# A change to a kernel

A Trainium2 kernel in raw Bass. Each change is traced through the code before it is run; then its result is given, and at the end why.

## The inputs

From the reference program:

~~~python
kernel_name = 'mk_prb_d4_jaxref_r8_6595e9'
~~~

The reference program's inputs, by name, type and shape:

~~~text
L0_attn_z: float32 [8, 256, 128]
L0_attn_wq: float32 [128, 64]
L0_attn_wk: float32 [128, 64]
L0_attn_wv: float32 [128, 64]
L0_attn_fcq_w: float32 [64, 1024]
L0_attn_fcq_b: float32 [1024]
L0_attn_fck_w: float32 [64, 1024]
L0_attn_fck_b: float32 [1024]
L0_attn_fcv_w: float32 [64, 1024]
L0_attn_fcv_b: float32 [1024]
L0_attn_fco_w: float32 [1024, 128]
L0_attn_fco_b: float32 [128]
L0_ffn_ln_g: float32 [128]
L0_ffn_ln_b: float32 [128]
L0_ffn_w_qkv_l: float32 [128, 1536]
L0_ffn_w_out_l: float32 [512, 128]
L0_ffn_null_q: float32 [128]
L0_ffn_rt_q: float32 [1, 128]
L0_ffn_rt_kv: float32 [1, 128]
L0_ffn_rms_g: float32 [128]
L0_ffn_w_q_h: float32 [128, 512]
L0_ffn_w_kv_h: float32 [128, 8, 128]
L0_ffn_null_kv: float32 [2, 8, 64]
L0_ffn_w_out_h: float32 [512, 128]
L1_attn_Wq: float32 [256, 128]
L1_attn_Wk: float32 [256, 128]
L1_attn_Wv: float32 [1024, 128]
L1_attn_Wk_enc: float32 [256, 128]
L1_attn_Wv_enc: float32 [1024, 128]
L1_attn_Wout: float32 [128, 1024]
L1_ffn_w_router: float32 [8, 128]
L1_ffn_w1: float32 [8, 128, 176]
L1_ffn_w2: float32 [8, 176, 128]
L1_ffn_w3: float32 [8, 128, 176]
L2_attn_w_qkv: float32 [384, 128]
L2_attn_w_proj: float32 [128, 128]
L2_attn_b_proj: float32 [128]
L2_ffn_Wr: float32 [128, 8]
L2_ffn_W1: float32 [8, 128, 512]
L2_ffn_W2: float32 [8, 512, 128]
L3_attn_W_in: float32 [512, 128]
L3_attn_conv_w: float32 [256, 1, 4]
L3_attn_conv_b: float32 [256]
L3_attn_W_x: float32 [33, 256]
L3_attn_A_log: float32 [256, 16]
L3_attn_D_param: float32 [256]
L3_attn_W_dt: float32 [256, 1]
L3_attn_b_dt: float32 [256]
L3_attn_W_out: float32 [128, 256]
L3_ffn_qweights: int32 [6, 128, 128]
L3_ffn_scales: float32 [6, 128, 8]
L3_ffn_biases: float32 [6, 128]
L3_ffn_lora_a: float32 [6, 32, 128]
L3_ffn_lora_b: float32 [6, 128, 32]
L3_ffn_ln_gamma: float32 [3, 128]
L3_ffn_ln_beta: float32 [3, 128]
~~~

## The kernel

This version passes the check below. Parts that the changes do not touch are left out, as marked.

~~~python
from contextlib import ExitStack, contextmanager
import numpy as np
import concourse.bass as bass
from concourse import mybir
F32 = mybir.dt.float32
I32 = mybir.dt.int32
BF16 = mybir.dt.bfloat16
ALU = mybir.AluOpType
ACT = mybir.ActivationFunctionType
AXX = mybir.AxisListType.X
BATCH, SEQ, DIM = 8, 256, 128
P = 128
TOKENS = BATCH * SEQ
TILES = TOKENS // P
SUB = SEQ // P
CHUNK = 512
CHUNKS = TOKENS // CHUNK
CT = CHUNK // P
LN_EPS = 1e-5
HEADS = 16
HD = 64
# ... lines 22 to 41 left out
L3_IN, L3_N, L3_CONV = 256, 16, 4
L3_DC = L3_IN // P
L3_R, L3_GROUP, L3_LIN = 32, 16, 6
PART_ROWS = 32
# ... lines 46 to 58 left out
        self.engine, self.sem, self.n = engine, sem, 0
# ... lines 60 to 67 left out
def layer_norm_stage(nc, k, loads=(), first=None):
    with signals(nc, "x_loaded", "weights_loaded", "dve_step", "moments_ready", "rstd_ready", "tile_normed", "group_turned", "group_saved") as s:
        with nc.Block() as block:
            @block.sync
            def _(sp):
                if first is not None:
                    sp.dma_start(k.x[:, :, :], first).then_inc(s.x_loaded, 16)
                    sp.dma_start(k.ident[:, :], k.dram["ident"]).then_inc(s.x_loaded, 16)
# ... lines 76 to 109 left out
            def _(act):
                act.wait_ge(s.moments_ready, 1)
                nc.scalar.activation(k.rstd[:, :], k.rstd[:, :], ACT.Sqrt).then_inc(s.rstd_ready, 1)
                for g in range(CHUNKS):
                    act.wait_ge(s.group_turned, g + 1)
                    nc.scalar.activation(k.xnT[:, CHUNK * g:CHUNK * (g + 1)], bank(k, g % 2)[:, :], ACT.Copy).then_inc(s.group_saved, 1)
def layer0_prepare_stage(nc, k, w):
    with signals(nc, "dve_step", "moments_ready", "factors_ready", "light_normed", "rms_normed", "turned", "saved", "logits_made", "logits_saved", "route_dve", "route_act",
                 "fused_made", "fused_saved", "nullw_made", "act_step", "pool_step", "scaled", "values_turned", "values_saved",
                 "folded", "folded_saved", "bias_made", "bias_summed", "bias_added", "mask_cast", "null_weighted") as s:
        with nc.Block() as block:
            @block.vector
            def _(dve):
# ... lines 123 to 157 left out
                for j in range(2):
                    rows = slice(HD * j, HD * (j + 1))
                    nc.vector.tensor_copy(w.wo_folded[rows, :, :].rearrange("p o e -> p (o e)"),
                                          k.psum_all[rows, (2 - 2 * j) * CHUNK:(4 - 2 * j) * CHUNK]).then_inc(s.folded_saved, 1)
# ... lines 162 to 176 left out
            def _(act):
# ... lines 178 to 195 left out
                nc.scalar.activation(w.null_out[0:8, :], bank(k, 4)[0:8, 0:P], ACT.Copy).then_inc(s.act_step, 1)
                nc.scalar.activation(w.qkbias[:, 0, :], w.qkbias[:, 0, :], ACT.Copy, scale=HD ** -0.5).then_inc(s.act_step, 1)
# ... lines 198 to 266 left out
    before, early, late = [], [[] for _ in range(SEQS * PAIRS + 4)], [[] for _ in range(SEQS * PAIRS + 4)]
# ... lines 268 to 277 left out
def pair_attention_stage(nc, k, b, c, fills=()):
# ... lines 279 to 282 left out
    before, early, late = pair_jobs(ffn)
# ... lines 284 to 305 left out
    with signals(nc, "filled", "x_copied", "job_made", "act_saved_job", "dve_saved_job", "scores_ready", "negmax_ready", "key_max_ready", "probs_ready", "null_args",
# ... lines 307 to 312 left out
        with nc.Block() as block:
            @block.gpsimd
            def _(pool):
                def copy_inputs(q):
                    if q >= 2:
                        wait_made(pool, last_input_job(q - 2))
                    cols = slice(q * SEQ, (q + 1) * SEQ)
                    for i, src in enumerate((c.w.xlT, c.w.xrT) if ffn else (k.xnT,)):
                        nc.gpsimd.tensor_copy(k.xb[:, q % 2, i, :], src[:, cols]).then_inc(s.x_copied, 1)
# ... lines 322 to 333 left out
            def _(pe):
# ... lines 335 to 375 left out
                def turn(u):
                    pe.wait_ge(s.probs_normed, 2 * SUB * (u + 1))
                    for j in range(2):
                        if u >= 1:
                            pe.wait_ge(s.turned_saved, 2 * u - 1 + j)
                        for kt in range(SUB):
                            for t in range(SUB):
                                last = nc.tensor.transpose(k.psum[TA + j][:, SEQ * kt + P * t:SEQ * kt + P * (t + 1)],
                                                           k.probs[:, 2 * (u % PAIR_BUF) + j, t, P * kt:P * (kt + 1)], k.ident[:, :])
                        last.then_inc(s.turned, 1)
# ... lines 386 to 398 left out
                def add_to_output(u):
# ... lines 400 to 404 left out
                    for t in range(SUB):
                        cols = slice(P * t, P * (t + 1))
# ... lines 407 to 431 left out
            def _(act):
# ... lines 433 to 462 left out
                def save_out(u):
                    act.wait_ge(s.values_weighed, u + 1)
                    nc.scalar.activation(k.outT[:, u // PAIRS % 2, u % PAIRS, :], k.psum[OB][:, 0:SEQ], ACT.Copy).then_inc(s.out_saved, 1)
# ... lines 466 to 653 left out
    before = [("straight", 0, 0), ("swapped", 0, 0), ("straight", 0, 1), ("swapped", 0, 1)]
# ... lines 655 to 666 left out
def narrow_attention_stage(nc, k, w):
# ... lines 668 to 671 left out
    before, pre, early, late = narrow_jobs()
# ... lines 673 to 689 left out
    with signals(nc, "rows_sent", "first_loaded", "weights_loaded", "job_made", "job_saved", "query_ready", "sum_ready", "keys_ready", "scores_ready", "max_taken",
# ... lines 691 to 695 left out
        with nc.Block() as block:
# ... lines 697 to 815 left out
            def _(act):
# ... lines 817 to 823 left out
                def save_out(g):
# ... lines 825 to 828 left out
                    nc.scalar.activation(k.outT[:, q % 2, n, :], k.psum[OB][:, 0:SEQ], ACT.Copy).then_inc(s.out_saved, 1)
# ... lines 830 to 837 left out
            def _(dve):
# ... lines 839 to 876 left out
                def maxima(g, half):
# ... lines 878 to 881 left out
                    into = k.row_max[:, q % 2, n // 2, :, :].rearrange("p t (j c) -> p j t c", c=PART_ROWS)[:, 2 * half:2 * half + 2, :, 16 + n % 2]
# ... lines 883 to 915 left out
def taylor_attention_stage(nc, k, w):
# ... lines 917 to 922 left out
    before, slots = taylor_jobs()
# ... lines 924 to 936 left out
    with signals(nc, "rows_sent", "first_loaded", "weights_loaded", "job_made", "act_saved_job", "dve_saved_job", "scores_ready", "squared", "kernel_ready", "weighed", "product_saved", "norm_ready", "recip_ready",
# ... lines 938 to 942 left out
        with nc.Block() as block:
            @block.gpsimd
            def _(pool):
                low, high = slice(0, L1_ENC), slice(L1_ENC, P)
                nc.gpsimd.memset(w.values1[:, :, :, :, HD:V1], 1.0).then_inc(s.background, 1)
                for n, (rows, cols, value) in enumerate(((low, slice(HD, V1), 1.0), (high, slice(V1 + HD, 2 * V1), 1.0), (low, slice(V1, 2 * V1), 0.0),
                                                         (high, slice(0, V1), 0.0))):
                    pool.wait_ge(s.background, n + 1)
                    nc.gpsimd.memset(w.v_enc[rows, :, :, cols], value).then_inc(s.background, 1)
# ... lines 952 to 959 left out
            def _(pe):
                def do(job):
# ... lines 962 to 986 left out
                    else:
                        wait_saved(pe, ("y_turn", q, QUADS - 1))
                        for t in range(SUB):
                            for o in range(PAIRS):
                                last = nc.tensor.matmul(jb[:, P * t:P * (t + 1)], k.outT[:, q % 2, o, P * t:P * (t + 1)], w.w_out[:, o, :],
# ... lines 992 to 1049 left out
            def _(act):
                def do(job):
# ... lines 1052 to 1056 left out
                    if what == "values":
# ... lines 1058 to 1060 left out
                        ins = nc.scalar.activation(w.values1[:, q % 2, t, PAIRS * half:PAIRS * (half + 1), 0:HD], jb[:, :].rearrange("p (h d) -> p h d", d=HD),
                                                   ACT.Copy)
                    elif what == "enc_values":
                        nc.scalar.activation(w.v_enc[0:L1_ENC, q % 2, :, 0:HD], jb[0:L1_ENC, :].rearrange("p (o d) -> p o d", d=HD), ACT.Copy)
                        ins = nc.scalar.activation(w.v_enc[L1_ENC:P, q % 2, :, V1:V1 + HD], jb[L1_ENC:P, :].rearrange("p (o d) -> p o d", d=HD), ACT.Copy)
                    else:
                        if q >= 2 and i == 0:
                            wait_made(act, ("output", q - 2, 0))
                        ins = nc.scalar.activation(k.outT[:, q % 2, 2 * i:2 * i + 2, :].rearrange("p o n -> p (o n)"), jb[:, :], ACT.Copy)
# ... lines 1070 to 1078 left out
                def save_product(g, c):
# ... lines 1080 to 1083 left out
                    nc.scalar.activation(w.product[:, c, :], ob[:, 0:4 * V1], ACT.Copy).then_inc(s.product_saved, 1)
# ... lines 1085 to 1152 left out
def gate_stage(nc, k, w, router, renormalise, zeros=()):
# ... lines 1154 to 1158 left out
    with signals(nc, "logits_made", "centred", "exped", "dve_step", "marked", "counted", "rows_copied") as s:
        with nc.Block() as block:
# ... lines 1161 to 1174 left out
            def _(act):
                act.wait_ge(s.centred, 1)
                nc.scalar.activation(k.gate[:, :, :], k.gate[:, :, :], ACT.Exp).then_inc(s.exped, 1)
                nc.scalar.activation(w.rows[:, :, 0:P], k.xn[:, :, :], ACT.Copy).then_inc(s.rows_copied, 1)
# ... lines 1179 to 1267 left out
def sparse_experts_stage(nc, k, w, gated):
# ... lines 1269 to 1271 left out
    with signals(nc, "loaded_0", "loaded_1", "loaded_2", "padded", "row_turned", "row_saved", "up_made", "silu_ready", "hidden_ready", "hidden_turned",
# ... lines 1273 to 1280 left out
        with nc.Block() as block:
            @block.sync
            def _(sp):
# ... lines 1284 to 1292 left out
                for c in range(CHUNKS):
                    for r in range(2):
                        first = TOKENS * r + CHUNK * c
                        sp.dma_start(w.picked[:, r, CT * c:CT * (c + 1), :], w.found[first:first + CHUNK, :].rearrange("(t p) n -> p t n", p=P))\
                            .then_inc(fetched[c], 16)
            @block.tensor
            def _(pe):
                def turn_row(i):
# ... lines 1301 to 1303 left out
                    nc.tensor.transpose(k.psum[i % 2][:, 0:P], w.ring[:, i // SLOT_CHUNK % CHUNK_RING, i % SLOT_CHUNK, 0:P], k.ident[:, :])\
# ... lines 1305 to 1309 left out
                for i in range(N + 2):
# ... lines 1311 to 1319 left out
                    if 0 <= i - 1 < N:
# ... lines 1321 to 1324 left out
                        for f in range(FC):
                            last = nc.tensor.transpose(k.psum[4 + j % 2][:, P * f:P * (f + 1)], w.hid[:, j % 2, P * f:P * (f + 1)],
                                                       k.ident[:, :])
# ... lines 1328 to 1338 left out
            def _(act):
                def save_row(i):
# ... lines 1341 to 1343 left out
                    nc.scalar.activation(w.row_T[:, i % 2, :], k.psum[i % 2][:, 0:P], ACT.Copy).then_inc(s.row_saved, 1)
                save_row(0)
                for i in range(N + 2):
# ... lines 1347 to 1358 left out
                    if 0 <= i - 2 < N:
# ... lines 1360 to 1363 left out
                        nc.scalar.activation(w.y_rows[:, j % 4, :], k.psum[6 + j % 2][:, 0:P], ACT.Copy).then_inc(s.y_saved, 1)
# ... lines 1365 to 1372 left out
            def _(dve):
                def find_dest(c):
# ... lines 1375 to 1380 left out
                    nc.vector.scalar_tensor_tensor(w.dest[:, tiles], w.flags[:, tiles], float(TOKENS), w.ring[:, c % CHUNK_RING, 0:count, P],
# ... lines 1382 to 1405 left out
                            nc.vector.scalar_tensor_tensor(k.x[:, t, :], w.picked[:, r, t, :], k.gate_top[:, r, t:t + 1], k.x[:, t, :], ALU.mult, ALU.add)\
                                .then_inc(s.x_added, 1)
L3_RING = 4
def ssm_prepare_stage(nc, k, w):
    with signals(nc, "cleared", "x_made", "x_saved", "x_tapped", "z_made", "z_saved", "conv_made", "ssm_ready", "proj_made", "proj_saved", "dt_made",
                 "dt_biased", "dt_folded", "dt_exped", "dt_logged", "decay_exped", "dve_step", "conv_step", "lora_made", "linear_made", "linear_turned",
                 "linear_saved", "b_made", "c_stored") as s:
        def cols(g):
# ... lines 1414 to 1421 stand in the diff
                sp.wait_ge(s.proj_saved, CHUNKS)
                sp.dma_start(k.c_rows, w.projT[L3_N:2 * L3_N, :]).then_inc(s.c_stored, 16)
                sp.wait_ge(s.c_stored, 16)
# ... lines 1425 to 1431 stand in the diff
                def make_x(g):
                    if g >= 2:
                        pe.wait_ge(s.x_tapped, L3_DC * (g - 1))
                    for m in range(L3_DC):
# ... lines 1436 to 1463 stand in the diff
                    last = nc.tensor.matmul(k.psum[4 + l // 4][:, P * (l % 4):P * (l % 4 + 1)], w.lora_b[:, l, :], w.lora_a[:, l, :],
                                            start=True, stop=True)
# ... lines 1466 to 1489 stand in the diff
            @block.scalar
            def _(act):
                def save_x(g):
                    act.wait_ge(s.cleared, 1)
                    for m in range(L3_DC):
                        act.wait_ge(s.x_made, L3_DC * g + m + 1)
                        made = k.psum[2 * (g % 2) + m][:, :]
                        nc.scalar.activation(w.padded[:, m, seqs(g), L3_CONV - 1:], made.rearrange("p (b n) -> p b n", b=2), ACT.Copy).then_inc(s.x_saved, 1)
                        nc.scalar.activation(w.xs[:, m, cols(g)], made, ACT.Copy, scale=w.conv_w[:, m, L3_CONV - 1:L3_CONV]).then_inc(s.x_tapped, 1)
                def silu(g):
                    for m in range(L3_DC):
                        act.wait_ge(s.conv_made, L3_DC * g + m + 1)
# ... lines 1502 to 1509 stand in the diff
                        nc.scalar.activation(w.z[:, m, cols(g)], k.psum[2 * (g % 2) + m][:, :], ACT.Silu).then_inc(s.z_saved, 1)
                def soften(g):
                    for m in range(L3_DC):
                        act.wait_ge(s.dt_folded, L3_DC * g + m + 1)
                        nc.scalar.activation(w.xdt[:, m, cols(g)], w.xdt[:, m, cols(g)], ACT.Exp).then_inc(s.dt_exped, 1)
                    for m in range(L3_DC):
                        act.wait_ge(s.dt_exped, L3_DC * g + m + 1)
                        nc.scalar.activation(w.xdt[:, m, cols(g)], w.xdt[:, m, cols(g)], ACT.Ln, bias=1.0).then_inc(s.dt_logged, 1)
                save_x(0)
                save_x(1)
# ... lines 1520 to 1545 stand in the diff
                def convolve(g):
                    start = conv.n
                    for j in range(L3_CONV - 1):
                        for m in range(L3_DC):
                            if j == 0:
                                dve.wait_ge(s.x_saved, L3_DC * g + m + 1)
                                dve.wait_ge(s.x_tapped, L3_DC * g + m + 1)
                            else:
                                dve.wait_ge(s.conv_step, start + L3_DC * (j - 1) + m + 1)
                            out = w.xs[:, m, cols(g)].rearrange("p (b n) -> p b n", b=2)
                            last = nc.vector.scalar_tensor_tensor(out, w.padded[:, m, seqs(g), j:j + SEQ], w.conv_w[:, m, j:j + 1], out, ALU.mult, ALU.add)
                            if j < L3_CONV - 2:
                                conv.add(last)
                            else:
                                last.then_inc(s.conv_made, 1)
# ... lines 1561 to 1568 stand in the diff
                        nc.vector.scalar_tensor_tensor(w.xdt[:, m, cols(g)], w.dt[:, m, cols(g)], -1.0, w.dt[:, m, cols(g)], ALU.mult, ALU.min)\
                            .then_inc(s.dt_folded, 1)
                def finish_dt(g):
                    for m in range(L3_DC):
                        dve.wait_ge(s.dt_logged, L3_DC * g + m + 1)
                        step.add(nc.vector.scalar_tensor_tensor(w.dt[:, m, cols(g)], w.dt[:, m, cols(g)], 0.0, w.xdt[:, m, cols(g)], ALU.max, ALU.add))
                    step.wait()
                    for m in range(L3_DC):
                        step.add(nc.vector.tensor_tensor(w.xdt[:, m, cols(g)], w.dt[:, m, cols(g)], w.xs[:, m, cols(g)], ALU.mult))
                step.add(nc.vector.tensor_scalar(w.linear[:, :, :], w.codes[:, :, :], 1.0 / 7.5, -1.0, ALU.mult, ALU.add))
                step.wait()
                grouped = w.linear[:, :, :].rearrange("p l (g n) -> p (l g) n", n=L3_GROUP)
# ... lines 1581 to 1587 stand in the diff
                    width = (4, 2)[i]
                    part = w.linear[:, 4 * i:4 * i + width, :].rearrange("p l n -> p (l n)")
# ... lines 1590 to 1606 stand in the diff
    RING, PARTS_RING, C_RING, LATE = 6, 3, 3, 2
    PER_Q = L3_N * L3_DC
    TURN_AT, GATE_AT, OUT_AT, ADD_AT = 10, 6, 5, 18
    with signals(nc, "inputs_turned", "inputs_saved", "parts_scaled", "first_scaled", "parts_turned", "c_loaded_0", "c_loaded_1", "c_loaded_2", "decay_ready", "scanned", "weighted", "summed", "skipped", "y_ready", "out_made", "x_added") as s:
        c_loaded = (s.c_loaded_0, s.c_loaded_1, s.c_loaded_2)
        def acc(q, m):
            return 4 + 2 * (q % 2) + m
        with nc.Block() as block:
            @block.sync
            def _(sp):
                for r in range(STEPS):
                    q, n = r // L3_N, r % L3_N
                    if r >= C_RING:
                        sp.wait_ge(s.weighted, L3_DC * (r - C_RING + 1))
                    sp.dma_start(w.c_all[:, r % C_RING, :], k.c_rows[n, CHUNK * q:CHUNK * (q + 1)].partition_broadcast(P)).then_inc(c_loaded[r % C_RING], 16)
            @block.tensor
            def _(pe):
                def turn_inputs(q):
                    if q >= 2:
                        pe.wait_ge(s.x_added, q - 1)
                    for j in range(CT):
                        for m in range(L3_DC):
                            at = L3_DC * j + m
                            last = nc.tensor.transpose(k.psum[acc(q, at // 4)][:, P * (at % 4):P * (at % 4 + 1)],
                                                       w.xdt[:, m, CHUNK * q + P * j:CHUNK * q + P * (j + 1)], k.ident[:, :])
                    last.then_inc(s.inputs_turned, 1)
                def turn_parts(r):
                    pe.wait_ge(s.parts_scaled, (CT - 1) * (r + 1))
                    pe.wait_ge(s.first_scaled, r + 1)
                    for m in range(L3_DC):
# ... lines 1637 to 1639 left out
                        for j in range(CT):
                            last = nc.tensor.transpose(k.psum[u % PARTS_RING][:, P * j:P * (j + 1)], w.parts[:, r % 2, j, P * m:P * (m + 1)], k.ident[:, :])
                        last.then_inc(s.parts_turned, 1)
                def accumulate(r):
                    q, n = r // L3_N, r % L3_N
                    if n == 0:
                        pe.wait_ge(s.inputs_saved, q + 1)
                    for m in range(L3_DC):
                        u = L3_DC * r + m
                        pe.wait_ge(s.weighted, u + 1)
                        nc.tensor.matmul(k.psum[acc(q, m)][:, :], k.ident[:, :], w.weighted[:, u % RING, :],
                                         start=(n == 0), stop=(n == L3_N - 1)).then_inc(s.summed, 1)
                def project(q):
                    pe.wait_ge(s.y_ready, L3_DC * (q + 1))
                    for j in range(CT):
                        for m in range(L3_DC):
                            last = nc.tensor.matmul(k.psum[acc(q, 0)][:, P * j:P * (j + 1)], w.gated[:, m, P * j:P * (j + 1)], w.w_out[:, m, :],
                                                    start=(m == 0), stop=(m == L3_DC - 1))
                    last.then_inc(s.out_made, 1)
                turn_inputs(0)
                for r in range(STEPS):
                    q, n = r // L3_N, r % L3_N
# ... lines 1662 to 1664 left out
                    if n == OUT_AT and q >= 1:
                        project(q - 1)
# ... lines 1667 to 1670 left out
                project(CHUNKS - 1)
            @block.scalar
            def _(act):
                def save_inputs(q):
                    act.wait_ge(s.inputs_turned, q + 1)
                    if q >= 2:
                        act.wait_ge(s.parts_scaled, (CT - 1) * L3_N * (q - 1))
                        act.wait_ge(s.first_scaled, L3_N * (q - 1))
                    nc.scalar.activation(w.xdtT[:, q % 2, :, :].rearrange("p j d -> p (j d)"), k.psum_all[:, CHUNK * acc(q, 0):CHUNK * (acc(q, 1) + 1)],
                                         ACT.Copy).then_inc(s.inputs_saved, 1)
                save_inputs(0)
                for r in range(STEPS):
                    q, n = r // L3_N, r % L3_N
# ... lines 1684 to 1687 left out
                    for j in range(1, CT):
                        nc.scalar.activation(w.parts[:, r % 2, j, :], w.xdtT[:, q % 2, j, :], ACT.Copy, scale=w.b_cols[:, CT * q + j, n:n + 1])\
                            .then_inc(s.parts_scaled, 1)
                    for m in range(L3_DC):
                        u = L3_DC * r + m
                        if u >= L3_RING:
                            act.wait_ge(s.scanned, u - L3_RING + 1)
                        nc.scalar.activation(w.decay[:, u % L3_RING, :, 1:],
                                             w.dt[:, m, CHUNK * q:CHUNK * (q + 1)].rearrange("p (b n) -> p b n", n=SEQ)[:, :, 1:],
                                             ACT.Exp, scale=w.a_neg[:, m, n:n + 1]).then_inc(s.decay_ready, 1)
# ... lines 1698 to 1709 left out
            def _(dve):
                def scan(u):
# ... lines 1712 to 1715 left out
                    nc.vector.tensor_tensor_scan(w.state[:, u % RING, :], w.decay[:, u % L3_RING, :, :].rearrange("p b n -> p (b n)"),
                                                 k.psum[u % PARTS_RING][:, :], 0.0, ALU.mult, ALU.add).then_inc(s.scanned, 1)
                def scale_first(r):
                    q, n = r // L3_N, r % L3_N
# ... lines 1720 to 1723 left out
                    nc.vector.tensor_scalar(w.parts[:, r % 2, 0, :], w.xdtT[:, q % 2, 0, :], w.b_cols[:, CT * q, n:n + 1], None, ALU.mult)\
                        .then_inc(s.first_scaled, 1)
                def gate(q):
# ... lines 1727 to 1729 left out
                    for m in range(L3_DC):
                        cols = slice(CHUNK * q, CHUNK * (q + 1))
                        nc.vector.scalar_tensor_tensor(w.gated[:, m, :], w.xs[:, m, cols], w.d_skip[:, m:m + 1], k.psum[acc(q, m)][:, :],
                                                       ALU.mult, ALU.add).then_inc(s.skipped, 1)
                    for m in range(L3_DC):
                        dve.wait_ge(s.skipped, L3_DC * q + m + 1)
                        nc.vector.tensor_tensor(w.gated[:, m, :], w.gated[:, m, :], w.z[:, m, CHUNK * q:CHUNK * (q + 1)], ALU.mult).then_inc(s.y_ready, 1)
# ... lines 1737 to 1753 left out
def quantised_ffn_stage(nc, k, w, out):
    BLOCKS = L3_LIN // 2
    UNITS = BLOCKS * CHUNKS
    with signals(nc, "first_made", "biased", "dve_step", "moments_ready", "rstd_ready", "scales_ready", "normed", "turned", "gelu_ready", "second_made",
# ... lines 1758 to 1760 left out
        def chunk(u):
            return slice(CHUNK * (u % CHUNKS), CHUNK * (u % CHUNKS + 1))
        def chunk_tiles(u):
            return slice(CT * (u % CHUNKS), CT * (u % CHUNKS + 1))
        with nc.Block() as block:
# ... lines 1766 to 1772 left out
            def _(pe):
                def first(u):
# ... lines 1775 to 1778 left out
                    for j in range(CT):
                        c = CHUNK * (u % CHUNKS) + P * j
                        last = nc.tensor.matmul(k.psum[u % CHUNKS][:, P * j:P * (j + 1)], h[:, c:c + P], w.linearT[:, 2 * (u // CHUNKS), :],
                                                start=True, stop=True)
                    last.then_inc(s.first_made, 1)
                def turn(u):
                    pe.wait_ge(s.normed, CT * (u + 1))
                    if u >= 2:
                        pe.wait_ge(s.gelu_ready, u - 1)
                    for j in range(CT):
                        last = nc.tensor.transpose(k.psum[4 + u % 2][:, P * j:P * (j + 1)], w.y[:, CT * (u % CHUNKS) + j, :], k.ident[:, :])
                    last.then_inc(s.turned, 1)
                def second(u):
# ... lines 1792 to 1794 left out
                    nc.tensor.matmul(k.psum[6 + u % 2][:, :], w.linearT[:, 2 * (u // CHUNKS) + 1, :], w.gelu[:, u % 2, :], start=True, stop=True)\
                        .then_inc(s.second_made, 1)
                def turn_back(g):
                    pe.wait_ge(s.h_ready, UNITS - CHUNKS + g + 1)
                    pe.wait_ge(s.biased, UNITS - CHUNKS + g + 1)
                    for j in range(CT):
                        c = CHUNK * g + P * j
                        last = nc.tensor.transpose(k.psum[g][:, P * j:P * (j + 1)], w.hT[:, c:c + P], k.ident[:, :])
                    last.then_inc(s.h_turned, 1)
                for u in range(CHUNKS):
                    first(u)
                for blk in range(BLOCKS):
                    u, then = CHUNKS * blk, CHUNKS * (blk + 1)
                    more = first if blk + 1 < BLOCKS else lambda v: turn_back(v - UNITS)
                    turn(u)
                    turn(u + 1)
                    second(u)
                    turn(u + 2)
                    second(u + 1)
                    more(then)
                    turn(u + 3)
                    second(u + 2)
                    more(then + 1)
                    second(u + 3)
                    more(then + 2)
                    more(then + 3)
            @block.scalar
            def _(act):
                def root(i):
                    tiles = couple_tiles(i)
                    act.wait_ge(s.moments_ready, i + 1)
                    nc.scalar.activation(k.rstd[:, tiles], k.rstd[:, tiles], ACT.Sqrt).then_inc(s.rstd_ready, 1)
                def normalise(u):
                    act.wait_ge(s.scales_ready, u // 2 + 1)
# ... lines 1829 to 1847 left out
            def _(dve):
# ... lines 1849 to 1902 left out
                for blk in range(BLOCKS - 1):
                    u, then = CHUNKS * blk, CHUNKS * (blk + 1)
                    add_back(u)
                    add_back(u + 1)
                    add_bias(then)
                    statistics(then)
                    add_back(u + 2)
                    add_bias(then + 1)
                    statistics(then + 1)
# ... lines 1912 to 1914 left out
                    add_bias(then + 2)
                    add_bias(then + 3)
                    statistics(then + 2)
                    statistics(then + 3)
# ... lines 1919 to 1925 left out
                add_rows(1)
                add_back(u + 3)
                add_rows(2)
                add_rows(3)
def layer3(nc, k, d, out):
    with ExitStack() as held:
        def sb(name, shape, dt=F32):
# ... lines 1933 to 1947 stand in the diff
        layer_norm_stage(nc, k, loads)
        with nc.sbuf_tensor("padded", [P, L3_DC, BATCH, L3_CONV - 1 + SEQ], F32) as padded:
            w.padded = padded
            ssm_prepare_stage(nc, k, w)
        with ExitStack() as scan:
            def sc(name, shape):
                return scan.enter_context(nc.sbuf_tensor(name, shape, F32))
            w.c_all, w.weighted, w.state = sc("c_all", [P, 3, CHUNK]), sc("weighted", [P, 6, CHUNK]), sc("state", [P, 6, CHUNK])
            w.parts, w.xdtT, w.gated = sc("parts", [P, 2, CT, L3_IN]), sc("xdtT", [P, 2, CT, L3_IN]), sc("gated", [P, L3_DC, CHUNK])
            ssm_scan_stage(nc, k, w)
        with ExitStack() as ffn:
            w.y = k.xn
            w.hT = ffn.enter_context(nc.sbuf_tensor("hT", [P, TOKENS], F32))
            w.gelu = ffn.enter_context(nc.sbuf_tensor("gelu", [P, 2, CHUNK], F32))
            w.shift = ffn.enter_context(nc.sbuf_tensor("shift", [P, TILES], F32))
            quantised_ffn_stage(nc, k, w, out)
def layer0(nc, k, d):
    with ExitStack() as held:
        def sb(name, shape):
            return held.enter_context(nc.sbuf_tensor(name, shape, F32))
        w = Names(
            cols=sb("norm_cols", [P, 3]), inT=sb("in_T", [HD, 3, P]), fc=sb("fc", [HD, 3, HEADS * HD]), fused=sb("fused", [P, 2, HEADS * HD]),
# ... lines 1970 to 1973 left out
            route_tokens=sb("route_tokens", [P, BATCH, 16]), xlT=sb("xlT", [P, TOKENS]), xrT=sb("xrT", [P, TOKENS]),
            null_out=sb("null_out", [P, P]), earlier=k.gate_cmp[:, 0:4, :, :].rearrange("p j t e -> p (j t e)").rearrange("p (t n) -> p t n", t=SUB), compare=k.masked_scores[:, :, :, :].rearrange("p i t n -> p (i t) n"),
            scores_all=k.probs[:, 0:4, :, :].rearrange("p i t n -> p (i t) n"))
        loads = [(w.cols[:, :], d["cols"]), (w.inT[:, :, :], d["inT"]), (w.fc[:, :, :], d["fc"]), (w.qkbias[:, :, :], d["qkbias"]),
# ... lines 1978 to 1996 left out
def use_experts_buffers(k, w, width):
    flat = k.queryT[:, :, :].rearrange("p h n -> p (h n)")
    w.hid = flat[:, 0:2 * width].rearrange("p (i n) -> p i n", i=2)
    w.silu = flat[:, 2 * CHUNK:2 * CHUNK + 2 * L1_H].rearrange("p (i n) -> p i n", i=2)
    w.row_T = flat[:, 3 * CHUNK:3 * CHUNK + 2 * P].rearrange("p (i n) -> p i n", i=2)
    w.flags = flat[:, 3 * CHUNK + 2 * P:3 * CHUNK + 2 * P + SLOT_TILES]
    values = k.values[:, :, :, :].rearrange("p i t n -> p (i t n)")
    w.hid_T = values[:, 0:2 * CHUNK].rearrange("p (i n) -> p i n", i=2)
    w.y_rows = values[:, 2 * CHUNK:3 * CHUNK].rearrange("p (i n) -> p i n", i=4)
    w.picked = k.keys[:, :, :].rearrange("p h n -> p (h n)").rearrange("p (r t n) -> p r t n", r=2, t=TILES)
    w.dest = k.dest
def layer1(nc, k, d):
    with ExitStack() as held:
        def sb(name, shape):
            return held.enter_context(nc.sbuf_tensor(name, shape, F32))
        w = Names(
            w_q=sb("w_q", [P, 256]), w_k=sb("w_k", [P, 256]), w_k_enc=sb("w_k_enc", [P, 256]), w_v=sb("w_v", [P, 1024]),
            w_v_enc=sb("w_v_enc", [P, 1024]), w_out=sb("w_out", [P, PAIRS, P]), router=sb("router1", [P, L1_E]),
# ... lines 2015 to 2025 left out
        loads = [(dst, d[name]) for dst, name in (
            (w.w_q[:, :], "w_q1"), (w.w_k[:, :], "w_k1"), (w.w_k_enc[:, :], "w_k_enc1"), (w.w_v[:, :], "w_v1"), (w.w_v_enc[:, :], "w_v_enc1"),
            (w.w_out[:, :, :], "w_out1"), (w.router[:, :], "router1"), (w.causal[:, :], "causal"), (k.counting[:, :], "counting"), (k.routing[:, :], "routing"))]
# ... lines 2029 to 2034 left out
        def sb(name, shape):
            return held.enter_context(nc.sbuf_tensor(name, shape, F32))
# ... lines 2037 to 2049 left out
def build(nc, d, out):
    with ExitStack() as held:
        def sb(name, shape, dt=F32):
            return held.enter_context(nc.sbuf_tensor(name, shape, dt))
        k = Names(
            dram=d, slots_1=nc.dram_tensor("slots_1", (SLOTS, SLOT_WIDTH), F32, kind="Internal").ap(),
            slots_2=nc.dram_tensor("slots_2", (SLOTS, SLOT_WIDTH), F32, kind="Internal").ap(),
            found_1=nc.dram_tensor("found_1", (2 * TOKENS + SLOTS, P), F32, kind="Internal").ap(),
            found_2=nc.dram_tensor("found_2", (2 * TOKENS + SLOTS, P), F32, kind="Internal").ap(),
            c_rows=nc.dram_tensor("c_rows", (L3_N, TOKENS), F32, kind="Internal").ap(), scratch=nc.dram_tensor("scratch", (BATCH, SEQ), F32, kind="Internal").ap(),
            psum_all=held.enter_context(nc.psum_tensor("psum_all", [P, 8 * CHUNK], F32)),
            x=sb("x", [P, TILES, P]), xn=sb("xn", [P, TILES, P]), xnT=sb("xnT", [P, TOKENS]), ident=sb("ident", [P, P]),
# ... lines 2062 to 2075 left out
        k.psum = [k.psum_all[:, CHUNK * i:CHUNK * (i + 1)] for i in range(8)]
        k.banks = k.psum_all[:, :].rearrange("p (b n) -> p b n", n=CHUNK)
# ... lines 2078 to 2115 left out
def rows_first(a, n):
    return a.reshape(n, P, -1).transpose(1, 0, 2)
def lay_out(i):
    z = np.zeros
    f = np.float32
    a = {}
    a["x"] = i["L0_attn_z"]
    a["ident"] = np.eye(P, dtype=f)
    a["cols"] = np.stack([i["L0_ffn_ln_g"], i["L0_ffn_ln_b"], i["L0_ffn_rms_g"]], 1)
    a["inT"] = np.stack([i[f"L0_attn_{n}"].T for n in ("wq", "wk", "wv")], 1)
    a["fc"] = np.stack([i[f"L0_attn_{n}"] for n in ("fcq_w", "fck_w", "fcv_w")], 1)
    a["qkbias"] = np.stack([i[f"L0_attn_fc{n}_b"].reshape(PAIRS, P).T for n in "qk"], 1)
    a["vbias"] = i["L0_attn_fcv_b"].reshape(PAIRS, P).T
# ... lines 2129 to 2131 left out
    a["qkv_l"] = i["L0_ffn_w_qkv_l"].reshape(P, 3, 512)
    kv = i["L0_ffn_w_kv_h"]
    a["qkv_h"] = np.stack([i["L0_ffn_w_q_h"], kv[:, :, :HD].reshape(P, 512), kv[:, :, HD:].reshape(P, 512)], 1)
# ... lines 2135 to 2141 left out
    a["null_k"], a["null_v"] = nk.reshape(-1), null_v
# ... lines 2143 to 2148 left out
    a["logk"] = np.log(np.array([[KQ]] * BATCH + [[KKV]] * BATCH, f))
    token = np.arange(SEQ)
    mine = (np.arange(P)[:, None, None] + P * np.arange(SUB)[None, :, None])
    window = z((P, P + SUB * SEQ), f)
    for j in range(2):
        for half in range(2):
            window[HD * j + half, 64 * half:64 * (half + 1)] = 1.0
            for t in range(SUB):
                window[HD * j + half, P + SEQ * t:P + SEQ * (t + 1)] = np.where(abs(2 * t + half - token // 64) <= 1, 0.0, -2.0 ** 127)
    a["window"] = window
    a["earlier"] = (token < mine).astype(f)
    r = np.arange(P)
    a["head16"] = (r[:, None] // L1_FD % 2 == np.arange(2)).astype(f)
    inv = (f(1.0) / f(10000.0) ** (np.arange(0, L2_D, 2, dtype=f) / f(L2_D))).astype(f)
    angle = (token.astype(f)[None, :] * inv[r % L2_D % 4][:, None]).astype(f)
    sign = np.where(r % L2_D < 4, -1.0, 1.0)[:, None]
    scale = np.array([L2_D ** -0.5, 1.0])[None, :, None]
    a["rot_cos"] = (np.cos(angle.astype(np.float64))[:, None, :] * scale).astype(f)
    a["rot_sin"] = ((sign * np.sin(angle.astype(np.float64)))[:, None, :] * scale).astype(f)
    for n, m in (("w_q1", "Wq"), ("w_k1", "Wk"), ("w_k_enc1", "Wk_enc"), ("w_v1", "Wv"), ("w_v_enc1", "Wv_enc")):
        a[n] = i[f"L1_attn_{m}"].T
    by_pair = [8 * half + 4 * c + 2 * j + one for half in range(2) for one in range(2) for c in range(2) for j in range(2)]
    a["w_out1"] = rows_first(i["L1_attn_Wout"].T.reshape(HEADS, HD, P)[by_pair].reshape(HEADS * HD, P), PAIRS)
    a["w_v_enc1"] = a["w_v_enc1"].reshape(P, HEADS, HD)[:, by_pair[0::2] + by_pair[1::2]].reshape(P, HEADS * HD)
    a["router1"] = i["L1_ffn_w_router"].T
    a["up1"] = np.concatenate([i["L1_ffn_w1"], i["L1_ffn_w3"]], 2).transpose(1, 0, 2).reshape(P, -1)
    down = z((L1_E, 2 * P, P), f)
    down[:, :L1_H] = i["L1_ffn_w2"]
    a["down1"] = rows_first(down.reshape(-1, P), 2 * L1_E).reshape(P, -1)
    a["counting"] = np.concatenate([(r[None, :] >= r[:, None]).astype(f), np.ones((P, P), f)], 1)
    carry = np.ones((L1_E, TILES), f)
    carry[:, 0] = 0.0
    row_of = [np.arange(L1_E), np.ones(L1_E), P * np.arange(TILES), carry.reshape(-1), np.arange(SLOT_TILES)]
    a["routing"] = np.concatenate([np.broadcast_to(np.concatenate(row_of), (P, ROUTING - TILES)), P * np.arange(TILES)[None, :] + r[:, None]], 1).astype(f)
    fill = z((SLOTS, SLOT_WIDTH), f)
    fill[:, P] = TOKENS + np.arange(SLOTS)
    fill[:, P + 1] = -1.0
    a["slot_fill"] = fill
    c = np.arange(P)
    tri = (c[None, :] >= r[:, None]).astype(f)
    a["causal"] = np.concatenate([tri, np.ones((P, P), f), tri], 1)
    w = i["L2_attn_w_qkv"].reshape(3, HEADS, L2_D, P)
    straight, swapped = [0, 2, 4, 6, 1, 3, 5, 7], [1, 3, 5, 7, 0, 2, 4, 6]
    w_rot = z((P, 2, 2, 2, 4, PART_ROWS), f)
    for turn, half, n, j, one in np.ndindex(2, 2, 2, 4, 2):
        w_rot[:, turn, half, n, j, L2_D * one:L2_D * (one + 1)] = w[n, 8 * half + 2 * j + one][swapped if turn else straight].T
    a["w_rot"] = w_rot.reshape(P, 8, P)
    row = r % PART_ROWS
    a["head_rows"] = np.stack([row // L2_D == 0, row // L2_D == 1, row == 16, row == 17], 1).astype(f)
    a["w_v2"] = w[2].reshape(P, P).T
    by_quad = [8 * (n // 2) + 2 * j + n % 2 for n in range(4) for j in range(4)]
    a["wo2"] = i["L2_attn_w_proj"].T.reshape(HEADS, L2_D, P)[by_quad].reshape(P, P)
    a["obias2"] = i["L2_attn_b_proj"]
    a["router2"] = i["L2_ffn_Wr"]
    a["up2"] = i["L2_ffn_W1"].transpose(1, 0, 2).reshape(P, -1)
    a["down2"] = rows_first(i["L2_ffn_W2"].reshape(-1, P), L2_E * L2_FC).reshape(P, -1)
# ... lines 2205 to 2215 stand in the diff
    a["codes"] = i["L3_ffn_qweights"].transpose(1, 0, 2)
    a["scales"] = i["L3_ffn_scales"].transpose(1, 0, 2).reshape(P, -1)
    a["lora_a"] = i["L3_ffn_lora_a"].transpose(1, 0, 2)
    a["lora_b"] = i["L3_ffn_lora_b"].transpose(2, 0, 1)
    a["gamma"], a["beta"] = i["L3_ffn_ln_gamma"].T, i["L3_ffn_ln_beta"].T
    a["bias_rows"] = i["L3_ffn_biases"][0::2].reshape(-1)
    a["bias_cols"] = i["L3_ffn_biases"][1::2].T
    return {n: np.ascontiguousarray(v) for n, v in a.items()}
def kernel(**inputs):
# ... lines 2225 to 2227 left out
    arrays = lay_out({n: np.asarray(v) for n, v in inputs.items()})
# ... lines 2229 to 2234 left out
~~~

## The check

Each version is built for the chip and then run in the instruction-level simulator with its race detector on. The run must end, and the outputs must be finite and agree with the reference within bounds. A version can fail by a data race, a semaphore race, a deadlock, NaN or inf, wrong values, a read of memory that it has not written, or a refusal by the build. The simulator fills memory that was never written with NaN and refuses most reads of bytes that still belong to an earlier tile.

## Change 1, to the kernel above

~~~diff
--- before.py
+++ after.py
@@ -1414,8 +1414,8 @@
             return slice(CHUNK * g, CHUNK * (g + 1))
         def seqs(g):
             return slice(2 * g, 2 * g + 2)
-        def proj_bank(g):
-            return 4 + g % 2
+        def dt_bank(g):
+            return (6, 7, 4, 5)[g]
         with nc.Block() as block:
             @block.sync
             def _(sp):
@@ -1425,7 +1425,6 @@
             @block.gpsimd
             def _(pool):
                 nc.gpsimd.memset(w.padded[:, :, :, 0:L3_CONV - 1], 0.0).then_inc(s.cleared, 1)
-                nc.gpsimd.memset(w.projT[:, :], 0.0).then_inc(s.cleared, 1)
                 nc.gpsimd.memset(w.decay[:, :, :, 0:1], 0.0).then_inc(s.cleared, 1)
             @block.tensor
             def _(pe):
@@ -1436,28 +1435,24 @@
                         nc.tensor.matmul(k.psum[2 * (g % 2) + m][:, :], w.w_in[:, P * m:P * (m + 1)], k.xnT[:, cols(g)], start=True, stop=True)\
                             .then_inc(s.x_made, 1)
                 def make_z(g):
-                    pe.wait_ge(s.x_tapped, L3_DC * CHUNKS)
+                    pe.wait_ge(s.proj_saved, CHUNKS)
                     if g >= 2:
                         pe.wait_ge(s.z_saved, L3_DC * (g - 1))
                     for m in range(L3_DC):
                         nc.tensor.matmul(k.psum[2 * (g % 2) + m][:, :], w.w_in[:, P * (L3_DC + m):P * (L3_DC + m + 1)], k.xnT[:, cols(g)],
                                          start=True, stop=True).then_inc(s.z_made, 1)
+                def make_dt(g):
+                    pe.wait_ge(s.ssm_ready, L3_DC * (g + 1))
+                    if g == 2:
+                        pe.wait_ge(s.linear_made, 2)
+                    for m in range(L3_DC):
+                        last = nc.tensor.matmul(k.psum[dt_bank(g)][:, :], w.w_low[:, m, :], w.xs[:, m, cols(g)], start=(m == 0), stop=(m == L3_DC - 1))
+                    last.then_inc(s.dt_made, 1)
                 def project(g):
-                    pe.wait_ge(s.ssm_ready, L3_DC * (g + 1))
-                    if g < 2:
-                        pe.wait_ge(s.linear_made, 2)
-                    else:
-                        pe.wait_ge(s.proj_saved, g - 1)
+                    pe.wait_ge(s.x_tapped, L3_DC * (3 if g < 2 else 4))
                     for m in range(L3_DC):
-                        last = nc.tensor.matmul(k.psum[proj_bank(g)][0:2 * L3_N + 1, :], w.w_x[:, m, :], w.xs[:, m, cols(g)],
-                                                start=(m == 0), stop=(m == L3_DC - 1))
+                        last = nc.tensor.matmul(k.psum[g][0:2 * L3_N, :], w.w_x[:, m, :], w.xs[:, m, cols(g)], start=(m == 0), stop=(m == L3_DC - 1))
                     last.then_inc(s.proj_made, 1)
-                def make_dt(g):
-                    pe.wait_ge(s.proj_saved, g + 1)
-                    if g >= 1:
-                        pe.wait_ge(s.dt_biased, L3_DC * g)
-                    for m in range(L3_DC):
-                        nc.tensor.matmul(k.psum[6 + m][:, :], w.w_dt[:, m, :], w.projT[:, cols(g)], start=True, stop=True).then_inc(s.dt_made, 1)
                 make_x(0)
                 make_x(1)
                 for l in range(L3_LIN):
@@ -1466,24 +1461,19 @@
                 last.then_inc(s.lora_made, 1)
                 make_x(2)
                 make_x(3)
-                project(0)
-                make_dt(0)
-                project(1)
-                make_dt(1)
+                for g in range(CHUNKS):
+                    make_dt(g)
+                    project(g)
                 make_z(0)
-                project(2)
-                make_dt(2)
                 make_z(1)
-                project(3)
-                make_dt(3)
-                pe.wait_ge(s.proj_saved, CHUNKS)
+                pe.wait_ge(s.dt_biased, L3_DC * 2)
                 for t in range(TILES):
-                    last = nc.tensor.transpose(k.psum[4][:, L3_N * t:L3_N * (t + 1)], w.projT[0:L3_N, P * t:P * (t + 1)], k.ident[0:L3_N, 0:L3_N])
+                    last = nc.tensor.transpose(k.psum[6][:, L3_N * t:L3_N * (t + 1)], w.projT[0:L3_N, P * t:P * (t + 1)], k.ident[0:L3_N, 0:L3_N])
                 last.then_inc(s.b_made, 1)
                 pe.wait_ge(s.linear_made, 2)
-                pe.wait_ge(s.dt_biased, L3_DC * CHUNKS)
                 for l in range(L3_LIN):
-                    last = nc.tensor.transpose(k.psum[6 + l // 4][:, P * (l % 4):P * (l % 4 + 1)], w.linear[:, l, :], k.ident[:, :])
+                    into = k.psum[7][:, P * l:P * (l + 1)] if l < 4 else k.psum[6][:, P * (l - 2):P * (l - 1)]
+                    last = nc.tensor.transpose(into, w.linear[:, l, :], k.ident[:, :])
                 last.then_inc(s.linear_turned, 1)
                 make_z(2)
                 make_z(3)
@@ -1502,8 +1492,7 @@
                         nc.scalar.activation(w.xs[:, m, cols(g)], w.xs[:, m, cols(g)], ACT.Silu, bias=w.conv_b[:, m:m + 1]).then_inc(s.ssm_ready, 1)
                 def save_projection(g):
                     act.wait_ge(s.proj_made, g + 1)
-                    act.wait_ge(s.cleared, 2)
-                    nc.scalar.activation(w.projT[0:2 * L3_N + 1, cols(g)], k.psum[proj_bank(g)][0:2 * L3_N + 1, :], ACT.Copy).then_inc(s.proj_saved, 1)
+                    nc.scalar.activation(w.projT[:, cols(g)], k.psum[g][0:2 * L3_N, :], ACT.Copy).then_inc(s.proj_saved, 1)
                 def save_z(g):
                     for m in range(L3_DC):
                         act.wait_ge(s.z_made, L3_DC * g + m + 1)
@@ -1520,26 +1509,22 @@
                 silu(0)
                 save_x(2)
                 silu(1)
+                save_x(3)
                 save_projection(0)
-                save_x(3)
                 silu(2)
                 save_projection(1)
                 silu(3)
                 nc.scalar.preload_act_table_set("natural_log_exp_and_others")
                 nc.scalar.activation(w.a_neg[:, :, :], w.a_neg[:, :, :], ACT.Exp).then_inc(s.decay_exped, 1)
                 save_projection(2)
-                soften(0)
-                soften(1)
                 save_projection(3)
-                soften(2)
-                soften(3)
+                for g in range(CHUNKS):
+                    soften(g)
                 for g in range(CHUNKS):
                     save_z(g)
                 act.wait_ge(s.linear_turned, 1)
-                for i in range(2):
-                    width = (4, 2)[i]
-                    nc.scalar.activation(w.linearT[:, 4 * i:4 * i + width, :].rearrange("p l n -> p (l n)"), k.psum[6 + i][:, 0:P * width], ACT.Copy)\
-                        .then_inc(s.linear_saved, 1)
+                nc.scalar.activation(w.linearT[:, 0:4, :].rearrange("p l n -> p (l n)"), k.psum[7][:, :], ACT.Copy).then_inc(s.linear_saved, 1)
+                nc.scalar.activation(w.linearT[:, 4:6, :].rearrange("p l n -> p (l n)"), k.psum[6][:, 2 * P:4 * P], ACT.Copy).then_inc(s.linear_saved, 1)
             @block.vector
             def _(dve):
                 step, conv = Steps(dve, s.dve_step), Steps(dve, s.conv_step)
@@ -1561,8 +1546,9 @@
                 def fold_dt(g):
                     for m in range(L3_DC):
                         u = L3_DC * g + m
-                        dve.wait_ge(s.dt_made, u + 1)
-                        nc.vector.tensor_scalar(w.dt[:, m, cols(g)], k.psum[6 + m][:, :], w.b_dt[:, m:m + 1], None, ALU.add).then_inc(s.dt_biased, 1)
+                        dve.wait_ge(s.dt_made, g + 1)
+                        nc.vector.tensor_scalar(w.dt[:, m, cols(g)], k.psum[dt_bank(g)][:, :], w.w_dt[:, m:m + 1], w.b_dt[:, m:m + 1], ALU.mult, ALU.add)\
+                            .then_inc(s.dt_biased, 1)
                     for m in range(L3_DC):
                         u = L3_DC * g + m
                         dve.wait_ge(s.dt_biased, u + 1)
@@ -1581,7 +1567,7 @@
                 step.add(nc.vector.tensor_tensor(grouped, grouped, w.scales[:, :].unsqueeze(2).to_broadcast([P, L3_LIN * P // L3_GROUP, L3_GROUP]),
                                                  ALU.mult))
                 step.wait()
-                dve.wait_ge(s.cleared, 3)
+                dve.wait_ge(s.cleared, 2)
                 convolve(0)
                 dve.wait_ge(s.lora_made, 1)
                 for i in range(2):
@@ -1590,17 +1576,14 @@
                     nc.vector.tensor_tensor(part, part, k.psum[4 + i][:, 0:P * width], ALU.add).then_inc(s.linear_made, 1)
                 for g in range(1, CHUNKS):
                     convolve(g)
-                fold_dt(0)
-                fold_dt(1)
-                fold_dt(2)
-                finish_dt(0)
-                fold_dt(3)
+                for g in range(CHUNKS):
+                    fold_dt(g)
                 dve.wait_ge(s.decay_exped, 1)
                 step.add(nc.vector.tensor_scalar(w.a_neg[:, :, :], w.a_neg[:, :, :], -1.0, None, ALU.mult))
-                for g in range(1, CHUNKS):
+                for g in range(CHUNKS):
                     finish_dt(g)
                 dve.wait_ge(s.b_made, 1)
-                nc.vector.tensor_copy(w.b_cols[:, :, :].rearrange("p t n -> p (t n)"), k.psum[4][:, 0:L3_N * TILES])
+                nc.vector.tensor_copy(w.b_cols[:, :, :].rearrange("p t n -> p (t n)"), k.psum[6][:, 0:L3_N * TILES])
 def ssm_scan_stage(nc, k, w):
     STEPS = CHUNKS * L3_N
     UNITS = STEPS * L3_DC
@@ -1933,15 +1916,15 @@
             return held.enter_context(nc.sbuf_tensor(name, shape, dt))
         w = Names(
             w_in=sb("w_in", [P, 4 * P]), conv_w=sb("conv_w", [P, L3_DC, L3_CONV]), conv_b=sb("conv_b", [P, L3_DC]),
-            w_x=sb("w_x", [P, L3_DC, 2 * L3_N + 1]), a_neg=sb("a_neg", [P, L3_DC, L3_N]), d_skip=sb("d_skip", [P, L3_DC]),
-            w_dt=sb("w_dt", [P, L3_DC, P]), b_dt=sb("b_dt", [P, L3_DC]), w_out=sb("w_out3", [P, L3_DC, P]),
+            w_x=sb("w_x", [P, L3_DC, 2 * L3_N]), a_neg=sb("a_neg", [P, L3_DC, L3_N]), d_skip=sb("d_skip", [P, L3_DC]),
+            w_low=sb("w_low", [P, L3_DC, P]), w_dt=sb("w_dt", [P, L3_DC]), b_dt=sb("b_dt", [P, L3_DC]), w_out=sb("w_out3", [P, L3_DC, P]),
             codes=sb("codes", [P, L3_LIN, P], I32), scales=sb("scales", [P, L3_LIN * P // L3_GROUP]), linear=sb("linear", [P, L3_LIN, P]),
             linearT=sb("linearT", [P, L3_LIN, P]), lora_a=sb("lora_a", [L3_R, L3_LIN, P]), lora_b=sb("lora_b", [L3_R, L3_LIN, P]),
             gamma=sb("gamma", [P, 3]), beta=sb("beta", [P, 3]), bias_rows=sb("bias_rows", [P, 3, P]), bias_cols=sb("bias_cols", [P, 3]),
             xs=sb("xs", [P, L3_DC, TOKENS]), z=sb("z", [P, L3_DC, TOKENS]), dt=sb("dt", [P, L3_DC, TOKENS]), xdt=sb("xdt", [P, L3_DC, TOKENS]),
-            projT=sb("projT", [P, TOKENS]), decay=sb("decay", [P, L3_RING, CHUNK // SEQ, SEQ]), b_cols=sb("b_cols", [P, TILES, L3_N]))
+            projT=sb("projT", [2 * L3_N, TOKENS]), decay=sb("decay", [P, L3_RING, CHUNK // SEQ, SEQ]), b_cols=sb("b_cols", [P, TILES, L3_N]))
         loads = [(w.w_in[:, :], d["w_in3"]), (w.conv_w[:, :, :], d["conv_w"]), (w.conv_b[:, :], d["conv_b"]), (w.w_x[:, :, :], d["w_x"]),
-                 (w.a_neg[:, :, :], d["a_log"]), (w.d_skip[:, :], d["d_skip"]), (w.w_dt[:, :, :], d["w_dt"]), (w.b_dt[:, :], d["b_dt"]),
+                 (w.a_neg[:, :, :], d["a_log"]), (w.d_skip[:, :], d["d_skip"]), (w.w_low[:, :, :], d["w_low"]), (w.w_dt[:, :], d["w_dt"]), (w.b_dt[:, :], d["b_dt"]),
                  (w.w_out[:, :, :], d["w_out3"]), (w.codes[:, :, :], d["codes"]), (w.scales[:, :], d["scales"]), (w.lora_a[:, :, :], d["lora_a"]),
                  (w.lora_b[:, :, :], d["lora_b"]), (w.gamma[:, :], d["gamma"]), (w.beta[:, :], d["beta"]),
                  (w.bias_rows[:, :, :].rearrange("p l n -> p (l n)"), d["bias_rows"].partition_broadcast(P)), (w.bias_cols[:, :], d["bias_cols"])]
@@ -2205,11 +2188,10 @@
     a["w_in3"] = i["L3_attn_W_in"].T
     a["conv_w"] = i["L3_attn_conv_w"].reshape(L3_DC, P, L3_CONV).transpose(1, 0, 2)
     w_x = rows_first(i["L3_attn_W_x"].T, L3_DC)
-    a["w_x"] = w_x
+    a["w_x"] = w_x[:, :, :2 * L3_N]
+    a["w_low"] = np.broadcast_to(w_x[:, :, 2 * L3_N:], (P, L3_DC, P))
     a["a_log"] = rows_first(i["L3_attn_A_log"], L3_DC)
-    w_dt = z((P, L3_DC, P), f)
-    w_dt[2 * L3_N] = i["L3_attn_W_dt"].reshape(L3_DC, P)
-    a["w_dt"] = w_dt
+    a["w_dt"] = i["L3_attn_W_dt"].reshape(L3_DC, P).T
     for n, m in (("conv_b", "conv_b"), ("d_skip", "D_param"), ("b_dt", "b_dt")):
         a[n] = i[f"L3_attn_{m}"].reshape(L3_DC, P).T
     a["w_out3"] = rows_first(i["L3_attn_W_out"].T, L3_DC)
~~~

### Trace

1. Hunks in order.
- `proj_bank` is replaced by `dt_bank(g)` = 6, 7, 4, 5.
- The `projT` memset goes; `cleared` totals 2.
- `make_z` waits on `proj_saved >= 4`. The new `make_dt` accumulates `w_low` x `xs` into `dt_bank(g)`, with one `dt_made` per chunk. `project` writes bank g, 32 partitions, and waits on `x_tapped`.
- PE order: `make_dt(g)`, `project(g)` for g = 0..3, `make_z(0)`, `make_z(1)`. The B transposes go to bank 6, columns 0:256. The `linear` transposes go to bank 7 and to bank 6, columns 256:512.
- `save_projection` reads bank g and drops its `cleared` wait.
- ACT order: `save_x(3)` precedes `save_projection(0)`; all `soften` calls follow `save_projection(3)`; `linearT` is copied from banks 7 and 6.
- `fold_dt` waits on `dt_made >= g + 1` and uses two pointer scalars.
- The DVE waits on `cleared >= 2`.
- DVE order: four folds, four finishes; `b_cols` is read from bank 6.
- Shapes: `w_x` [128,2,32], `w_low` [128,2,128], `w_dt` [128,2], `projT` [32,2048]; `w_low` joins `loads`.
- The host layout follows those shapes.

2. Arithmetic. Before, row 32 of `projT` held low[t] = sum over m, k of `w_x[k,m,32]`·`xs[k,m,t]`. `w_dt` was zero except in row 32, so dt[p,m,t] = W_dt[128m+p]·low[t] + b_dt. Now `w_low[k,m,j]` = `w_x[k,m,32]` for all j, so every partition of the bank holds low[t]. `w_dt[p,m]` = `reshape(L3_DC, P).T` = W_dt[128m+p]. Multiply then add gives the same value, and `lay_out` ends in `ascontiguousarray`, which materialises the broadcast.

3. Operands. `tensor_scalar` has one PSUM tensor input and two fp32 pointer scalars of the same dtype, which is legal. The matmuls give [128,512] and [32,512], one bank each, with `start` on m = 0. SBUF use falls by bytes: old `w_dt` 1024 becomes `w_low` 1024 plus 8, and `w_x` shrinks by 8. `w_low` sits in `loads`; the lines that count `weights_loaded` are left out. The number of loads goes from 17 to 18.

4. `projT` without its memset. Readers are the DMA of rows 16:32, after `proj_saved >= 4`, and the transposes of rows 0:16. Four copies write all 32 rows by 2048 columns. The removed `pe.wait_ge(s.proj_saved, CHUNKS)` is replaced by the same wait in `make_z(0)`, earlier in the PE stream. `cleared` takes two increments of 1 from one engine; ACT waits for 1, DVE for 2. The first count still belongs to the `padded` memset.

5. Banks 0 to 3 under `project`. `make_x(g)` writes banks 0,1 for g = 0,2 and banks 2,3 for g = 1,3. `save_x` reads each bank twice on ACT, and `x_tapped` rides on the second read; the Trainium skill, "PSUM — Partial Sum Buffer", states that the ScalarE queue is strict FIFO. `project(0)` and `project(1)` wait for `x_tapped >= 6`, the end of `save_x(2)`. `project(2)` and `project(3)` wait for 8, the end of `save_x(3)`. Both match the last readers. The dropped `ssm_ready` wait is supplied by `make_dt(g)` directly before. `make_z(0)` and `make_z(1)` overwrite banks 0 to 3 only after all four projections are saved.

6. dt banks. Banks 6 and 7 have no earlier user in this stage. The lora matmuls use banks 4 (l = 0..3) and 5 (l = 4, 5), which the DVE reads and signals through `linear_made`. `make_dt(2)` waits for `linear_made >= 2`, and that also covers bank 5 for g = 3. Each chunk has its own bank, so the removed `dt_biased` wait guarded nothing that is still reused. `fold_dt(3)` waits for `dt_made >= 4`, the final value.

7. Can the waits deadlock? ACT runs `save_x(0)`, `save_x(1)`, `silu(0)`, `save_x(2)`, `silu(1)`, `save_x(3)`, `save_projection(0)`. `make_x(2)` needs `x_tapped` 2 and `make_x(3)` needs 4. `project(0)` needs `ssm_ready` 2 and `x_tapped` 6, both earlier on ACT. `make_dt(1)` needs 4, from `silu(1)`. `silu(2)` needs `convolve(2)`, which needs `save_x(2)` and the lora adds. `make_dt(3)` needs `silu(3)`, which follows `save_projection(1)`, and `project(1)` is earlier on PE. `soften(g)` needs `fold_dt(g)`, which needs only `make_dt(g)`. `save_z` follows the four `soften` calls. `make_z(2)` waits for `z_saved >= 2` and `make_z(3)` for 4, both after `linear_turned` is posted. No cycle forms.

8. PE rewrites of banks 6 and 7. `dt_biased >= 4` means both reads of `fold_dt(0)` and both of `fold_dt(1)` are done, so the B and `linear` transposes follow those readers. For l = 4 the columns are 256:384 and for l = 5 they are 384:512, disjoint from B at 0:256. Transposes clear written-bits and not data, so B survives. The ACT copies read the matching columns.

9. Bank 6 now has two tenants. Is the DVE copy of `k.psum[6][:, 0:256]` ordered against the other users of columns 256:512? Its only direct wait is `b_made >= 1`, posted before the `linear` transposes are issued. Indirect waits: `finish_dt(3)` needs `dt_logged >= 8`, from `soften(3)`. ACT reaches `soften(3)` before any `save_z` and without waiting on `linear_turned`. So the DVE learns nothing about the l = 4, 5 transposes. In the other direction, those transposes wait only on `linear_made` and `dt_biased`, and the DVE copy carries no `then_inc`. The PE writes to bank 6 and the DVE read are unordered, on all 128 partitions.

10. The second pair: ACT's copy from `k.psum[6][:, 2 * P:4 * P]` waits on `linear_turned` and follows `save_z(3)`. No `save_z` waits on the DVE, and the DVE does not wait on `linear_saved`. The ACT read and the DVE read of bank 6 are also unordered. The Trainium skill, "PSUM — Partial Sum Buffer", states that two different engines on one bank and quadrant collide even at disjoint columns, reads against reads included. Before the change, the DVE read bank 4 while the `linear` traffic used banks 6 and 7, so this sharing is new.

11. Timing does not remove the fault. The DVE copy sits behind twelve `finish_dt`-side steps and probably runs after the PE transposes, while ACT's eight `save_z` activations start at the same point, after `soften(3)`. The two reads can therefore land close together. Whether the detector flags unordered accesses at disjoint bytes of one bank, or only overlapping ones, the Trainium skill does not say.

12. Weighing. Values, shapes, initialisation and semaphore counts hold in steps 2 to 8, and no deadlock appears. The one fault found is bank 6, where the final DVE copy has no ordering against the PE transposes for l = 4, 5 or against ACT's `linearT` copy. The bytes are disjoint, so a byte-level check could let it through, but the check counts bank conflicts as races. The forecast is a data race in the form of a PSUM bank conflict on bank 6.

Verdict before the run: it fails with a data race (chance of passing: 35 in 100).

### Result

The version failed with a data race.

~~~text
PsumBankConflict: PSUM bank conflict (core 0): DVE READ(psum_all) and the earlier PE WRITE(psum_all) both use PSUM bank 6, partitions 0-31, and nothing orders them: the earlier instruction is PE instruction #5808 and engine DVE is only synchronized with PE instructions through #5802.
Prior Instruction I-21084 :  PE Matmult out=[dt.float32@psum_all_set+3456:[[4096, 128], [1, 128]]] in=[dt.float32@ident_set:[[128, 128], [1, 128]], dt.float32@linear_set+640:[[768, 128], [1, 128]]] start_tensor_calc=True stop_tensor_calc=True is_transpose=True tile_size=(128, 128) tile_position=(0, 0)  update:S[linear_turned]++1
Current Instruction I-21329 : DVE TensorCopy wait:S[b_made]>=1 out=[dt.float32@b_cols_set:[[256, 128], [1, 256]]] in=[dt.float32@psum_all_set+3072:[[4096, 128], [1, 256]]] 
~~~

## Trying a fix

Step 9 found this fault. Offset 3456 is 3072 + 384, bank 6, and `linear_set+640` marks l = 5. The DVE copy's `b_made` wait reaches only PE #5802, not #5808. Moving B to bank 4 also removes step 10's ACT pair; a `linear_turned` wait would not.

~~~diff
--- before.py
+++ after.py
@@ -1467,7 +1467,7 @@
                 make_z(0)
                 make_z(1)
-                pe.wait_ge(s.dt_biased, L3_DC * 2)
+                pe.wait_ge(s.dt_biased, L3_DC * 3)
                 for t in range(TILES):
-                    last = nc.tensor.transpose(k.psum[6][:, L3_N * t:L3_N * (t + 1)], w.projT[0:L3_N, P * t:P * (t + 1)], k.ident[0:L3_N, 0:L3_N])
+                    last = nc.tensor.transpose(k.psum[4][:, L3_N * t:L3_N * (t + 1)], w.projT[0:L3_N, P * t:P * (t + 1)], k.ident[0:L3_N, 0:L3_N])
                 last.then_inc(s.b_made, 1)
                 pe.wait_ge(s.linear_made, 2)
@@ -1584,5 +1584,5 @@
                     finish_dt(g)
                 dve.wait_ge(s.b_made, 1)
-                nc.vector.tensor_copy(w.b_cols[:, :, :].rearrange("p t n -> p (t n)"), k.psum[6][:, 0:L3_N * TILES])
+                nc.vector.tensor_copy(w.b_cols[:, :, :].rearrange("p t n -> p (t n)"), k.psum[4][:, 0:L3_N * TILES])
 def ssm_scan_stage(nc, k, w):
     STEPS = CHUNKS * L3_N
~~~

Bank 4 last serves chunk 2, and `dt_biased >= 6` covers both reads of `fold_dt(2)`; afterwards only B uses it in this stage. The `linear` transposes keep banks 6 and 7, whose folds the same wait covers. The stricter wait needs only `make_dt(2)`, earlier on PE, so no cycle forms. No memory is added. What remains is a fault in left-out lines or in the values that the early stop hid, which looks unlikely. Chance of passing: 92 in 100.

The patched version passed the check.

The run confirms that bank 4 is free for B after `fold_dt(2)` and that no hidden fault shows; the patched version was not run on a chip. The patch cures the fault and gives up overlap of the transposes with `fold_dt(2)`. The forecast's "needs only `make_dt(2)`" is false: `fold_dt(2)` also follows `convolve(3)` on the DVE, and so needs `save_x(3)`. No cycle results.

## Why change 1 failed

A cross-engine pair on one PSUM bank and quadrant needs an order even when its columns are disjoint. In the original kernel the DVE copy read bank 4 while the `linear` traffic used banks 6 and 7, so separate banks protected these lines without any wait.

The Trainium skill, "PSUM — Partial Sum Buffer", states that such accesses collide, giving an error status and mostly wrong read data, so a chip is harmed whenever they overlap (not run).

The trace in hindsight. Step 9 decided it, and the message names its pair. Step 11 is false in "twelve `finish_dt`-side steps": four `finish_dt` calls issue 16 instructions, 17 with the `a_neg` negation. Its timing order was a guess. The result settles its doubt: the detector flags disjoint columns of one bank. Step 10's ACT and DVE pair was not reported, and the patched version does not have it. Step 7 is false in "`fold_dt(g)`, which needs only `make_dt(g)`": every `fold_dt` also follows `convolve(3)` on the DVE, and so needs `save_x(3)`; its conclusion that no cycle forms still holds. Step 3 is false in "SBUF use falls by bytes": the sizes it lists cancel, since `w_low` takes the 1024 bytes per partition of the old `w_dt`, the new `w_dt` adds 8 and `w_x` loses 8. Step 3 also left the `weights_loaded` count to left-out lines; the patched version keeps the added load and passes.

To carry over. When a change packs a second result into free columns of a PSUM bank, list every engine that touches that bank and quadrant, and check that each cross-engine pair is ordered, directly or through a chain of waits, or give one result another bank; disjoint columns do not separate them.
